# Graph layer: normalized node MLP, edge messages, segment sums, residual add

A Trainium2 kernel in raw Bass, and a series of changes to it. Each change is traced through the code, then its result is given.

The kernel normalizes the node rows, builds the tables u_tab and v_tab with PE, ACT and DVE, and then walks the edges in NG groups of 512. For each group Pool gathers u_tab rows, SP loads a 42-row window of v_tab and the group's local indices, and DVE builds the one-hot tiles hot_t and hot. PE sums rows into s_ps, ACT copies and applies tanh, DVE multiplies with the spread edge basis, and PE reduces the messages into seg_ps, which DVE adds into a window of acc_all. Near the end PE turns finished columns of acc into output slices in y_area, DVE adds them to x_sb, and SP and ACT store them. The engines are ordered by counted semaphores, group g raising the engines' per-group counts to g + 1, and slots rotate by group number; a flag selects a slower general path.

## The inputs

The reference program's inputs, by name, type and shape:

~~~text
x: float32 [6250, 64]
src: int32 [200000]
dst: int32 [200000]
edge_attr_8: float32 [200000, 8]
L0_gnn_pp_W1: float32 [64, 64]
L0_gnn_pp_b1: float32 [64]
L0_gnn_pp_W2: float32 [64, 64]
L0_gnn_pp_b2: float32 [64]
L0_gnn_pi_W1: float32 [128, 64]
L0_gnn_pi_b1: float32 [64]
L0_gnn_pi_W2: float32 [64, 64]
L0_gnn_pi_b2: float32 [64]
L0_gnn_pi_W3: float32 [64, 512]
L0_gnn_ii_W1: float32 [64, 64]
L0_gnn_ii_b1: float32 [64]
L0_gnn_ii_W2: float32 [64, 64]
L0_gnn_ii_b2: float32 [64]
~~~

## The kernel

This version passes the check below. Parts that the changes do not touch are left out, as marked.

~~~python
from contextlib import ExitStack
import numpy as np
import concourse.bass as bass
from concourse import mybir
def program(nc, x, src, dst, edge_attr, pp_W1, pp_b1, pp_W2, pp_b2, pi_W1, pi_b1, pi_W2, pi_b2, pi_W3,
            ii_W1, ii_b1, ii_W2, ii_b2, out, u_tab, v_tab, loc_tab):
    f32, i32, u32, bf16 = mybir.dt.float32, mybir.dt.int32, mybir.dt.uint32, mybir.dt.bfloat16
    ALU, ACT, AX = mybir.AluOpType, mybir.ActivationFunctionType, mybir.AxisListType
    N, D = x.shape
    E, NB = edge_attr.shape
    P = 128
    EPS = 1e-5
    NPP = 50
    NP = N // NPP
    PAIRS = NPP // 2
    CHUNKS = [(q, min(4, PAIRS - q)) for q in range(0, PAIRS, 4)]
    NC = len(CHUNKS)
    HALF = 24
    X_CUTS = [0, 8, 24, 50]
    ON_ACT = (5, 6)
    SHARES = (slice(0, 112), slice(112, NP))
    TILES = 4
    GE = P * TILES
    FULL = E // GE
    PART = (E - FULL * GE) // TILES
    NG = FULL + 1
    RB = 4
    RQ = -(-NG // RB)
    W = P // 3
    BW = 512
    NBLK = -(-N // BW)
    F = NB * D
    FC = F // P
    NBT = TILES * NB
    QT = P // TILES
    UR = 8
    VR = 4
    HR = 4
    BR = 8
    BT = 4
    PIECE = 16
    PIECES = -(-FULL // PIECE)
    LD = 8
    UN = UR
    EARLY = N // 5 * 4
    EPP, LPP = EARLY // NP, (N - EARLY) // NP
    SLICE = 6
    BATCHES = -(-EPP // SLICE)
    LATE_G = NG - 33
    Y_STEP = LATE_G + 6
    LOOP_END = Y_STEP // UN * UN
    TURN = NG - 4
    assert EPP * NP == EARLY and LPP * NP == N - EARLY and LPP == 10 and Y_STEP + 4 * BATCHES < NG + 4
    assert NP * NPP == N and PART * TILES + FULL * GE == E and F == FC * P and NG <= PIECE * PIECES
    assert 3 * NB <= QT == 32 and UN % BR == 0 and 2 * D == P and RQ <= P
    ctx = ExitStack()
    with ctx:
        def sb(name, shape, dt=f32):
            return ctx.enter_context(nc.sbuf_tensor(name, shape, dt))
        def sem(name):
            return ctx.enter_context(nc.semaphore(name))
        def sems(name, n):
            return [sem(f"{name}{i}") for i in range(n)]
        x_sb = sb("x_sb", [NP, NPP * D])
        basis = sb("basis", [P, NG * NBT])
        src_e = sb("src_e", [P, NG * TILES], i32)
        loc_e = sb("loc_e", [P, NG * TILES])
        dst_e = loc_e[:, :].bitcast(i32)
        base_row = sb("base_row", [1, NG], i32)
        acc_all = sb("acc_all", [P, NBLK * BW])
        acc = acc_all[0:D + 1, :]
        ident = sb("ident", [P, P])
        ident_b = sb("ident_b", [P, P], bf16)
        iota_f = sb("iota_f", [P, BW])
        iota_i = sb("iota_i", [P, 2], i32)
        iota_p = sb("iota_p", [P, 3])
        iota_8 = sb("iota_8", [P, 1])
        spread = sb("spread", [P, NB, D], bf16)
# ... lines 79 to 113 left out
        b2row = sb("b2row", [1, D])
        uvw = sb("uvw", [P, 2, P])
        stats = sb("stats", [NP, 7, NPP])
        rowst = sb("rowst", [RQ, 5, RB])
        span1 = sb("span1", [1, 2])
        ones1 = sb("ones1", [1, P])
        zero1 = sb("zero1", [P, 1])
        dst_raw = sb("dst_raw", [RQ, RB, GE], i32)
        loc_rows = sb("loc_rows", [RQ, RB, TILES, P], bf16)
        a_t = acc_all[:, 0:PAIRS * NP]
        def v_part(c):
            start = PAIRS * NP + 12 * D * c if c < 4 else 12 * D * (c - 4)
            return acc_all[0:NP, start:start + 3 * D * CHUNKS[c][1]].bitcast(bf16).rearrange(
                "p (i w d) -> p i w d", w=3, d=D)
        h_t = st_sb[:, :, 0:4 * NP]
        u_out = basis[0:NP, 8 * PIECE * NBT:8 * PIECE * NBT + NPP * D].rearrange("p (i d) -> p i d", d=D)
        v_rest = loc_bc[0:NP].rearrange("p r e -> p (r e)").bitcast(f32).rearrange("p (r i d) -> p r i d", r=2, d=D)
        node_area = o_sb[0:NP, :, :, :].rearrange("p a c e -> p (a c e)")
        xn = node_area[:, 0:NPP * D].rearrange("p (i d) -> p i d", d=D)
        bn = node_area[:, NPP * D:NPP * (D + 6)].rearrange("p (i s) -> p i s", s=6)
        spread_ps = ctx.enter_context(nc.psum_tensor("spread_ps", [P, TILES, FC * P], f32))
        bank = [spread_ps[:, i, :] for i in range(TILES)] + [
            ctx.enter_context(nc.psum_tensor(f"bank{i}", [P, 512], f32))[:, :] for i in range(TILES, 8)]
        s_ps = [bank[4][:, 0:2 * P], bank[5][:, 0:2 * P]]
        z_ps, t_ps = bank[6][:, 0:2 * P], bank[6][:, 2 * P:2 * P + TILES * D]
        seg_ps = bank[7][0:D + 1, 0:W]
        y_area = bank[7][0:NP, 2 * D:2 * D + SLICE * D]
        iota_ps = bank[7][:, D:D + W]
        pick_ps = bank[7][0:3 * W, D + W:D + W + 1]
        blk_ps = bank[7][0:D + 1, :]
        x_in = sems("x_in", len(X_CUTS) - 1)
        w1_in = sem("w1_in")
        w2_in = sem("w2_in")
        weights_in = sem("weights_in")
        padded = sem("padded")
        consts = sem("consts")
        rows_in = sem("rows_in")
        first = sem("first")
        var_made = sem("var_made")
        sq_done = sem("sq_done")
# ... lines 154 to 176 left out
        flag_ready = sem("flag_ready")
        base_read = sem("base_read")
        loc_ps = sem("loc_ps")
        acc_zero = sem("acc_zero")
        held = sem("held")
        ld = sems("ld", LD)
        last_in = sem("last_in")
        cols_in = sem("cols_in")
        u_in = sems("u_in", UR)
        v_in = sems("v_in", VR)
        loc_in = sems("loc_in", VR)
        part1 = sem("part1_")
        part1r = sem("part1r")
        part2 = sem("part2_")
        part3 = sem("part3_")
        loc_ready = sem("loc_ready")
        iota_ready = sem("iota_ready")
        hot_t_ready = sem("hot_t_ready")
        hot_ready = sem("hot_ready")
        s_ready = sem("s_ready")
        st_ready = sem("st_ready")
        turned = sem("turned")
        spread_ready = sem("spread_ready")
        o_ready = sem("o_ready")
        z_ready = sem("z_ready")
        tt_ready = sem("tt_ready")
        t_ps_ready = sem("t_ps_ready")
        t_ready = sem("t_ready")
        seg_ready = sem("seg_ready")
        acc_done = sem("acc_done")
        g_idx = sem("g_idx")
# ... lines 208 to 226 left out
        def nodes_of(c):
            q0, n = CHUNKS[c]
            return slice(2 * q0, 2 * (q0 + n)), 2 * n
        def ld_count(k):
            return 32 * (k // LD + 1)
        N_WEIGHTS = 8
        STEPS = range(NG + 5)
        def slices_of(b):
            return range(SLICE * b, min(SLICE * b + SLICE, EPP))
        def has(g):
            return 0 <= g < NG
        def store_late(eng, b, some):
            cols = slice(b * LPP // 2 * D, (b + 1) * LPP // 2 * D)
            ol = out[EARLY:N, :].rearrange("(p i) d -> p (i d)", i=LPP)
            eng.dma_start(ol[some, cols], x_sb[some, EPP * D:][:, cols]).then_inc(stored, 16)
        @block.sync
        def _(sp):
# ... lines 244 to 253 left out
            def cut_of(k):
                return slice(k * PIECE, min((k + 1) * PIECE, FULL))
            def load_src(k):
                sp.dma_start(src_to[:, cut_of(k), :], ids(src)[:, cut_of(k), :]).then_inc(ld[k % LD], 16)
            def load_basis(k):
                sp.dma_start(bv[:, cut_of(k), :], edges[:, cut_of(k), :]).then_inc(ld[k % LD], 16)
            def load_last():
                sp.dma_start(src_e[0:PART, FULL * TILES:], rest(src)).then_inc(last_in, 16)
                sp.dma_start(basis[0:PART, FULL * NBT:], edge_attr[FULL * GE:E, :].rearrange(
                    "(p j) b -> p (j b)", j=TILES)).then_inc(last_in, 16)
# ... lines 264 to 273 left out
            sp.dma_start(dst_raw[:, 0:RB - 1, :], dst[0:whole * GE].rearrange(
                "(b q e) -> q b e", b=RB - 1, e=GE)).then_inc(rows_in, 16)
            sp.dma_start(dst_raw[0:FULL - whole, RB - 1, :], dst[whole * GE:FULL * GE].rearrange(
                "(q e) -> q e", e=GE)).then_inc(rows_in, 16)
            sp.dma_start(dst_raw[FULL - whole:FULL - whole + 1, RB - 1, 0:E - FULL * GE],
                         dst[FULL * GE:E].rearrange("(q e) -> q e", q=1)).then_inc(rows_in, 16)
            load_basis(0)
            load_src(0)
# ... lines 282 to 290 left out
            def store_v():
                for c in range(NC):
                    i, n = nodes_of(c)
                    if c == 3:
                        sp.wait_ge(loc_made, 1)
                        sp.dma_start(loc_tab.rearrange("(b q) e -> q b e", b=RB),
                                     loc_rows[:, :, :, :].rearrange("q b j p -> q b (j p)")).then_inc(loc_stored, 16)
                    sp.wait_ge(v_ready, c + 1)
                    for some in SHARES:
                        sp.dma_start(v_v[some, i, :], v_part(c)[some].rearrange("p i w d -> p i (w d)")
                                     ).then_inc(v_stored, 16)
                sp.wait_ge(v_stored, 32 * NC)
                sp.wait_ge(loc_stored, 16)
                sp.wait_ge(u_stored, 32 * NC)
            sp.wait_ge(base_read, 1)
            sp.wait_ge(flag_ready, 1)
            is_fast = sp.value_load(fast[0:1, 0:1], min_val=0, max_val=1)
            def load_x():
                sides = [(0, EPP, x[0:EARLY, :]), (EPP, NPP, x[EARLY:N, :])]
                for lo, hi, of in sides:
                    for some in SHARES:
                        sp.dma_start(x_sb[some, lo * D:hi * D], of.rearrange("(p i) d -> p (i d)", i=hi - lo)[some, :]
                                     ).then_inc(x_again, 16)
            oe = out[0:EARLY, :].rearrange("(p i) d -> p (i d)", i=EPP)
            def store_early(lo, hi):
                cols = slice(lo * D, hi * D)
                for some in SHARES:
                    sp.dma_start(oe[some, cols], x_sb[some, cols]).then_inc(stored, 16)
            def store_rest():
                sp.wait_ge(y_ready, BATCHES)
                store_early(4 * SLICE, EPP)
                for b in range(2):
                    sp.wait_ge(y_ready, BATCHES + b + 1)
                    store_late(sp, b, SHARES[0])
                sp.wait_ge(stored, 128)
            with sp.If(is_fast):
                store_v()
                for n in range(NG):
                    if has(n):
                        g = n
                        k = g // PIECE + 2
                        if g % PIECE == 0 and k < PIECES:
                            if k >= LD:
                                sp.wait_ge(part1, k - LD + 1)
                            load_src(k)
                            load_basis(k)
                        if g == (PIECES - 2) * PIECE:
                            load_last()
                        if g == PIECE // 2:
                            load_x()
                        if g == NG - 6:
                            sp.wait_ge(y_ready, 4)
                            store_early(0, 4 * SLICE)
                        start = sp.value_load(base_row[0:1, g:g + 1], min_val=0, max_val=N - W)
                        if g >= VR:
                            sp.wait_ge(hot_t_ready, g - VR + 1)
                        sp.dma_start(loc_bc[0:3 * W, g % VR, :], loc_tab[g:g + 1, :].to_broadcast(
                            [3 * W, GE])).then_inc(loc_in[g % VR], 16)
                        if g >= VR:
                            sp.wait_ge(s_ready, g - VR + 1)
                        sp.dma_start(v_win[:, g % VR, :], v_tab[bass.ds(start, W), :, :].rearrange("n w d -> w n d")
                                     ).then_inc(v_in[g % VR], 16)
                store_rest()
            with sp.Else():
                store_v()
                for k in range(PIECES):
                    if k >= LD:
                        sp.wait_ge(ld[k % LD], ld_count(k - LD))
                    if k >= 2:
                        load_src(k)
                        load_basis(k)
                    sp.dma_start(dst_to[:, cut_of(k), :], ids(dst)[:, cut_of(k), :]).then_inc(cols_in, 16)
                load_last()
                sp.dma_start(dst_e[0:PART, FULL * TILES:], rest(dst)).then_inc(cols_in, 16)
                load_x()
                sp.wait_ge(y_ready, 4)
                store_early(0, 4 * SLICE)
                store_rest()
        @block.gpsimd
        def _(pool):
            nc.gpsimd.memset(w1[:], 0.0)
            nc.gpsimd.memset(dst_raw[:, RB - 1, :], N)
            pool.drain().then_inc(padded, 1)
            nc.gpsimd.memset(ident[:], 0.0)
            pool.drain()
            nc.gpsimd.affine_select(out=ident[:], in_=ident[:], compare_op=ALU.not_equal, fill=1.0, base=0,
                                    pattern=[[-1, P]], channel_multiplier=1)
# ... lines 378 to 380 left out
            nc.gpsimd.iota(iota_i[:, 0:1], pattern=[[0, 1]], base=0, channel_multiplier=1)
            pool.drain().then_inc(consts, 1)
            nc.gpsimd.iota(iota_f[:], pattern=[[1, BW]], base=0, channel_multiplier=0,
                           allow_small_or_imprecise_dtypes=True)
            nc.gpsimd.memset(b_parts[:], 0.0)
            nc.gpsimd.memset(t_sb[:], 1.0)
            nc.gpsimd.memset(basis[:, FULL * NBT:], 0.0)
            nc.gpsimd.memset(src_e[:, FULL * TILES:], 0)
            nc.gpsimd.memset(dst_e[:, FULL * TILES:], N)
            pool.drain().then_inc(consts, 1)
            pool.wait_ge(flag_ready, 1)
            is_fast = pool.value_load(fast[0:1, 0:1], min_val=0, max_val=1)
            with pool.If(is_fast):
                pool.wait_ge(u_stored, 32 * NC)
                for g in range(NG):
                    k = g // PIECE
                    if g == FULL:
                        pool.wait_ge(last_in, 32)
                    if g % PIECE == 0:
                        pool.wait_ge(ld[k % LD], ld_count(k))
                    if g >= UR:
                        pool.wait_ge(s_ready, g - UR + 1)
                    for j in range(TILES):
                        pool.indirect_dma_start(
                            out=u_rows[:, g % UR, j, :], out_offset=None, in_=u_tab[:, :],
                            in_offset=bass.IndirectOffsetOnAxis(
                                ap=src_e[:, g * TILES + j:g * TILES + j + 1].bitcast(u32), axis=0),
                        ).then_inc(u_in[g % UR], 16)
            with pool.Else():
                pool.wait_ge(u_stored, 32 * NC)
                pool.wait_ge(v_stored, 32 * NC)
                v_lines = v_tab.rearrange("n w d -> n (w d)")
                with pool.Fori(0, NG) as g:
                    pool.wait_ge(g_idx, g + 1)
                    pool.sem_inc(held, 1)
                    for j in range(TILES):
                        pool.indirect_dma_start(
                            out=u_rows[:, 0, j, :], out_offset=None, in_=u_tab[:, :],
                            in_offset=bass.IndirectOffsetOnAxis(ap=idx_u[:, j:j + 1].bitcast(u32), axis=0),
                        ).then_inc(g_rows, 16)
                        pool.indirect_dma_start(
                            out=v_rows[:, j, :, :].rearrange("p w d -> p (w d)"), out_offset=None, in_=v_lines,
                            in_offset=bass.IndirectOffsetOnAxis(ap=idx_v[:, j:j + 1].bitcast(u32), axis=0),
                        ).then_inc(g_rows, 16)
        @block.scalar
        def _(act):
# ... lines 427 to 436 left out
            def root(h):
                i = (slice(0, HALF), slice(HALF, NPP))[h]
                act.wait_ge(var_made, h + 1)
                nc.scalar.activation(stats[:, 4, i], stats[:, 3, i], ACT.Sqrt).then_inc(sq_done, 1)
            def norm(c, h):
                act.wait_ge(scales, h + 1)
                i, n = nodes_of(c)
                for k in range(i.start, i.stop):
                    last = nc.scalar.activation(xn[:, k, :], x3[:, k, :], ACT.Identity, bias=stats[:, 6, k:k + 1],
                                                scale=stats[:, 5, k:k + 1])
                last.then_inc(normed_a, 1)
            def relu(c):
                n = CHUNKS[c][1] * NP
                act.wait_ge(ht_ps_ready, c + 1)
                if c >= 2:
                    act.wait_ge(a_ps_ready, c - 1)
                nc.scalar.activation(h_t[:, c % 2, 0:n], bank[c % 2][:, 0:n], ACT.Relu).then_inc(ht_ready, 1)
            def tanh(c):
                q0, n = CHUNKS[c]
                act.wait_ge(a_ps_ready, c + 1)
                nc.scalar.activation(a_t[:, q0 * NP:(q0 + n) * NP], bank[2 + c % 2][:, 0:n * NP], ACT.Tanh,
                                     bias=b1col[:, 0:1]).then_inc(a_ready, 1)
# ... lines 459 to 483 left out
            def v_one(c):
                n = 2 * CHUNKS[c][1]
                act.wait_ge(v_ps_ready, c + 1)
                nc.scalar.copy(v_part(c)[:, :, 0, :],
                               bank[c % 4][0:NP, 0:n * D].rearrange("p (i d) -> p i d", d=D)).then_inc(v_first, 1)
            def v_two(c):
                n = 2 * CHUNKS[c][1]
                act.wait_ge(v_rested, c + 1)
                nc.scalar.copy(v_part(c)[:, :, 1, :], v_rest[:, c % 2, 0:n, :]).then_inc(v_second, 1)
            def places(b):
                return nc.scalar.activation(loc_rows[:, b, :, :].rearrange("q a (j e) -> q a j e", j=TILES),
                                            dst_raw[:, b, :].rearrange("q (a e j) -> q a j e", a=TILES, j=TILES),
                                            ACT.Identity, bias=rowst[:, 4, b:b + 1])
            act.wait_ge(rows_done, 1)
            for c in range(NC + 1):
# ... lines 499 to 504 left out
                if c == RB - 1:
                    act.drain().then_inc(loc_made, 1)
                if c == 1:
                    act.wait_ge(wprep_pe, 4)
# ... lines 509 to 514 left out
            act.wait_ge(v_stored, 32 * NC)
            nc.scalar.copy(acc, zero1[0:D + 1, 0:1].to_broadcast([D + 1, NBLK * BW])).then_inc(acc_zero, 1)
            act.wait_ge(flag_ready, 1)
            is_fast = act.value_load(fast[0:1, 0:1], min_val=0, max_val=1)
            def tanh_z(r):
                return nc.scalar.activation(tt_sb[:, r, :], z_ps, ACT.Tanh, bias=z_bias[:, 0:1])
            def copy_t(r):
                return nc.scalar.copy(t_sb[:, r, :, 0:D].rearrange("p (h q) c -> p q h c", h=2),
                                      t_ps.rearrange("p (q h c) -> p q h c", q=2, h=2))
# ... lines 524 to 531 left out
            def make_s(n):
                act.wait_ge(s_ready, n + 1)
                if has(n - 2):
                    act.wait_ge(o_ready, n - 1)
                copy_st(n % 2).then_inc(st_ready, 1)
            def make_t(g):
                act.wait_ge(z_ready, g + 1)
                if g >= 2:
                    act.wait_ge(t_ps_ready, g - 1)
                tanh_z(g % 2).then_inc(tt_ready, 1)
                act.wait_ge(t_ps_ready, g + 1)
                if g >= 2:
                    act.wait_ge(seg_ready, g - 1)
                copy_t(g % 2).then_inc(t_ready, 1)
            def store_rest():
                for b in range(2):
                    act.wait_ge(y_ready, BATCHES + b + 1)
                    store_late(act, b, SHARES[1])
# ... lines 550 to 558 left out
            with act.Else():
                with act.Fori(0, NG) as g:
                    act.wait_ge(g_ps, g + 1)
                    copy_st(0)
                    act.drain().then_inc(g_st, 1)
                    act.wait_ge(g_z, g + 1)
                    tanh_z(0).then_inc(g_tt, 1)
# ... lines 566 to 569 left out
        def _(dve):
            x3 = x_sb[:, :].rearrange("p (i d) -> p i d", d=D)
            def bn_stats(i):
                for k in i:
                    last = nc.vector.bn_stats(bn[:, k, :], x3[:, k, :])
                return last
# ... lines 576 to 588 left out
            def scale(h):
                i = (slice(0, HALF), slice(HALF, NPP))[h]
                dve.wait_ge(sq_done, h + 1)
                nc.vector.reciprocal(stats[:, 5, i], stats[:, 4, i])
                dve.drain()
                nc.vector.scalar_tensor_tensor(out=stats[:, 6, i], in0=stats[:, 0, i], scalar=-1.0,
                                               in1=stats[:, 5, i], op0=ALU.mult, op1=ALU.mult).then_inc(scales, 1)
# ... lines 596 to 603 left out
            def u_copy(c):
                i, n = nodes_of(c)
                dve.wait_ge(u_ps_ready, c + 1)
                nc.vector.tensor_copy(u_out[:, i, :], bank[4 + c % 2][0:NP, 0:n * D].rearrange(
                    "p (i d) -> p i d", d=D)).then_inc(u_ready, 1)
# ... lines 609 to 656 left out
            nc.vector.tensor_scalar(spread[:], iota_f[:, 0:NB].unsqueeze(2).to_broadcast([P, NB, D]),
                                    iota_8[:, 0:1], None, ALU.is_equal).then_inc(made, 1)
            u_copy(4)
            u_copy(5)
# ... lines 661 to 668 left out
            dve.drain()
            nc.vector.tensor_scalar(fast[:], span1[:, 0:1], float(W), None, ALU.is_lt).then_inc(flag_ready, 1)
            nc.vector.tensor_copy(base_row[:], bank[2][0:1, 0:NG]).then_inc(base_read, 1)
            dve.wait_ge(flag_ready, 1)
            is_fast = dve.value_load(fast[0:1, 0:1], min_val=0, max_val=1)
            def v_less(c):
                n = 2 * CHUNKS[c][1]
                dve.wait_ge(v_first, c + 1)
                if c >= 2:
                    dve.wait_ge(v_ready, c - 1)
                nc.vector.tensor_tensor(v_rest[:, c % 2, 0:n, :], bank[c % 4][0:NP, 0:n * D].rearrange(
                    "p (i d) -> p i d", d=D), v_part(c)[:, :, 0, :], ALU.subtract).then_inc(v_rested, 1)
            def v_three(c):
                n = 2 * CHUNKS[c][1]
                dve.wait_ge(v_second, c + 1)
                nc.vector.tensor_tensor(v_part(c)[:, :, 2, :], v_rest[:, c % 2, 0:n, :], v_part(c)[:, :, 1, :],
                                        ALU.subtract).then_inc(v_ready, 1)
# ... lines 686 to 690 left out
            def products(r):
                return nc.vector.tensor_tensor(
                    o_sb[:, r, :, :].rearrange("p c (j e) -> p j c e", j=TILES),
                    st_sb[:, r, :].rearrange("p (j e) -> p j e", j=TILES).unsqueeze(2).to_broadcast(
                        [P, TILES, FC, P]),
                    spread_ps[:, :, :].rearrange("p j (c e) -> p j c e", c=FC), ALU.mult)
            def span_of(k):
                return min(PIECE, NG - k * PIECE)
            def parts_of(k):
                return b_parts[:, k % 2 * PIECE:k % 2 * PIECE + span_of(k), :, :]
            def rest_of(k):
                return b_rest[:, 0:span_of(k), :, :]
            def basis_of(k):
                return basis[:, k * PIECE * NBT:(k * PIECE + span_of(k)) * NBT].rearrange(
                    "p (g t b) -> p g t b", t=TILES, b=NB)
            def split_first(k):
                dve.wait_ge(ld[k % LD], ld_count(k))
                if k == PIECES - 1:
                    dve.wait_ge(last_in, 32)
                if k >= 2:
                    dve.wait_ge(turned, (k - 1) * (PIECE // BT))
                nc.vector.tensor_copy(parts_of(k)[:, :, :, 0:NB], basis_of(k)).then_inc(part1, 1)
            def split_less(k):
                dve.wait_ge(part1, k + 1)
                nc.vector.tensor_tensor(rest_of(k), basis_of(k), parts_of(k)[:, :, :, 0:NB], ALU.subtract
                                        ).then_inc(part1r, 1)
            def split_second(k):
                dve.wait_ge(part1r, k + 1)
                nc.vector.tensor_copy(parts_of(k)[:, :, :, NB:2 * NB], rest_of(k)).then_inc(part2, 1)
            def split_third(k):
                dve.wait_ge(part2, k + 1)
                nc.vector.tensor_tensor(parts_of(k)[:, :, :, 2 * NB:3 * NB], rest_of(k),
                                        parts_of(k)[:, :, :, NB:2 * NB], ALU.subtract).then_inc(part3, 1)
            def turn(m):
                g = m * BT
                dve.wait_ge(part3, g // PIECE + 1)
                if g >= BR:
                    dve.wait_ge(spread_ready, g - BR + BT)
                nc.vector.transpose(
                    bt_sb[:, g % BR:g % BR + BT, :].rearrange("p g e -> p (g e)"),
                    b_parts[:, g % (2 * PIECE):g % (2 * PIECE) + BT, :, :].rearrange("p g t q -> p (g t q)")
                ).then_inc(turned, 1)
            def places():
                dve.wait_ge(loc_ps, 1)
                for a in range(TILES):
                    last = nc.vector.tensor_copy(loc_e[:, :].rearrange("p (g a) -> p a g", a=TILES)[:, a],
                                                 bank[4 + a][:, 0:NG])
                last.then_inc(loc_ready, 1)
            def iotas():
                dve.wait_ge(loc_ready, 1)
                nc.vector.tensor_copy(pick_ps, iota_p[0:3 * W, 0:1])
                nc.vector.tensor_copy(iota_ps, iota_f[:, 0:W])
                dve.drain().then_inc(iota_ready, 1)
            def pick_t(g):
                dve.wait_ge(loc_in[g % VR], 16 * (g // VR + 1))
                if g >= 2:
                    dve.wait_ge(s_ready, g - 1)
                nc.vector.tensor_tensor(hot_t[:, g % 2, :], loc_bc[0:3 * W, g % VR, :],
                                        pick_ps.to_broadcast([3 * W, GE]), ALU.is_equal).then_inc(hot_t_ready, 1)
            def add_early(b):
                cols = slice(slices_of(b).start * D, slices_of(b).stop * D)
                dve.wait_ge(y_ps, b + 1)
                nc.vector.tensor_tensor(x_sb[:, cols], x_sb[:, cols], y_area[:, 0:len(slices_of(b)) * D], ALU.add
                                        ).then_inc(y_ready, 1)
            def add_late():
                for b in range(2):
                    cols = slice((EPP + b * LPP // 2) * D, (EPP + (b + 1) * LPP // 2) * D)
                    dve.wait_ge(y_ps, BATCHES + b + 1)
                    nc.vector.tensor_tensor(x_sb[:, cols], x_sb[:, cols], bank[b][0:NP, 0:LPP // 2 * D], ALU.add
                                            ).then_inc(y_ready, 1)
            with dve.If(is_fast):
                split_first(0)
                split_less(0)
                split_second(0)
                split_third(0)
                turn(0)
                places()
                iotas()
                dve.wait_ge(iota_ready, 1)
                pick_t(0)
                for n in STEPS:
                    if n == 4:
                        dve.wait_ge(acc_zero, 1)
                    if has(n - 4):
                        g = n - 4
                        start = dve.value_load(base_row[0:1, g:g + 1], min_val=EARLY if g >= LATE_G else 0,
                                               max_val=N - W)
                        window = acc_all[0:D + 1, bass.ds(start, W)]
                        if g >= 1:
                            dve.wait_ge(acc_done, g)
                        dve.wait_ge(seg_ready, g + 1)
                    if has(n + 1):
                        pick_t(n + 1)
                    if has(n - 2):
                        r = n - 2
                        if r >= HR:
                            dve.wait_ge(seg_ready, r - HR + 1)
                        nc.vector.tensor_tensor(
                            hot[:, r % HR, :, :],
                            loc_e[:, r * TILES:(r + 1) * TILES].unsqueeze(2).to_broadcast([P, TILES, W]),
                            iota_ps.unsqueeze(1).to_broadcast([P, TILES, W]),
                            ALU.is_equal).then_inc(hot_ready, 1)
                    if has(n - 4):
                        nc.vector.tensor_tensor(window, window, seg_ps, ALU.add).then_inc(acc_done, 1)
                    b = (n - Y_STEP) // 4 - 1
                    if n >= Y_STEP + 4 and n % 4 == Y_STEP % 4 and b < BATCHES:
                        dve.wait_ge(x_again, 64)
                        add_early(b)
                    k = n // PIECE + 1
                    if k < PIECES:
                        if n % PIECE == 6:
                            split_first(k)
                        if n % PIECE == 8:
                            split_less(k)
                        if n % PIECE == 10:
                            split_second(k)
                        if n % PIECE == 12:
                            split_third(k)
                    if n % BT == 2 and has(n + 2):
                        turn((n + 2) // BT)
                    if has(n - 1):
                        g = n - 1
                        dve.wait_ge(st_ready, g + 1)
                        if g >= 2:
                            dve.wait_ge(z_ready, g - 1)
                        dve.wait_ge(spread_ready, g + 1)
                        products(g % 2).then_inc(o_ready, 1)
                add_late()
            with dve.Else():
                for k in range(PIECES - LD, PIECES):
# ... lines 821 to 824 left out
                dve.sem_inc(g_seg, 1)
                with dve.Fori(0, NG) as g:
                    nc.vector.tensor_copy(idx_u[:], src_e[:, bass.ds(g * TILES, TILES)])
                    nc.vector.tensor_copy(dcur[:], dst_e[:, bass.ds(g * TILES, TILES)])
                    for a in range(TILES):
                        for j in range(TILES):
                            nc.vector.tensor_copy(dhot[QT * j:QT * (j + 1), a:a + 1],
                                                  dst_e[QT * a:QT * (a + 1), bass.ds(g * TILES + j, 1)])
                    values = basis[:, bass.ds(g * NBT, NBT)].rearrange("p (t b) -> p t b", b=NB)
                    parts = b_parts[:, 0, :, :]
                    left = b_rest[:, 0, :, :]
                    nc.vector.tensor_copy(parts[:, :, 0:NB], values)
                    dve.drain()
                    nc.vector.tensor_scalar(idx_v[:], dcur[:], float(N - 1), None, ALU.min).then_inc(g_idx, 1)
                    nc.vector.tensor_tensor(left, values, parts[:, :, 0:NB], ALU.subtract)
                    dve.drain()
# ... lines 841 to 855 left out
                    with dve.Fori(0, NBLK) as blk:
# ... lines 857 to 866 left out
                        dve.drain()
                dve.drain().then_inc(acc_ready, 1)
                dve.wait_ge(x_again, 64)
                for b in range(BATCHES):
# ... lines 871 to 873 left out
        def _(pe):
            TWICE = (slice(0, D), slice(D, P))
            def transposes(c):
# ... lines 877 to 879 left out
                else:
                    pe.wait_ge(normed_v, len([k for k in range(c) if k not in ON_ACT]) + 1)
                if c >= 2:
                    pe.wait_ge(ht_ready, c - 1)
# ... lines 884 to 905 left out
            def u_rows_of(c):
                pe.wait_ge(a_ready, c + 1)
                if c == 0:
                    pe.wait_ge(wprep_act, 3)
                if c >= 2:
                    pe.wait_ge(u_ready, c - 1)
                layer2(c, 0, bank[4 + c % 2]).then_inc(u_ps_ready, 1)
            def v_rows_of(c):
                if c >= 4:
                    pe.wait_ge(v_rested, c - 3)
                layer2(c, 1, bank[c % 4]).then_inc(v_ps_ready, 1)
            def warm(n):
                for _ in range(n):
                    nc.tensor.matmul(bank[7][:, 0:P], ident[:], ident[:], start=True, stop=True)
# ... lines 920 to 993 left out
            is_fast = pe.value_load(fast[0:1, 0:1], min_val=0, max_val=1)
            def has_group(n, u, lag, first, last_pass):
                if first:
                    return u >= lag
                return not last_pass or n + u - lag < NG
            def sum_v(u):
                for q in range(2):
                    for j in range(2):
                        tile = 2 * q + j
                        nc.tensor.matmul(
                            s_ps[u % 2][TWICE[j], q * P:(q + 1) * P].rearrange("k (a e) -> k a e", a=TILES),
                            v_win[:, u % VR, :],
                            hot_t[:, u % 2, :].rearrange("w (a t e) -> w t a e", a=TILES, t=TILES)[:, tile],
                            start=(q == 0), stop=False)
            def place_rows(rows, r, alone):
                for q in range(2):
                    last = nc.tensor.matmul(s_ps[r][:, q * P:(q + 1) * P],
                                            rows[:, 2 * q:2 * q + 2, :].rearrange("p j k -> p (j k)"), ident[:],
                                            start=alone and q == 0, stop=(q == 1))
                return last
# ... lines 1014 to 1021 left out
            def z_group(r):
                for c in range(FC):
                    for h in range(2):
                        last = nc.tensor.matmul(z_ps[h * D:(h + 1) * D, 0:2 * P], g_sb[:, c, :],
                                                o_sb[:, r, c, 2 * h * P:(2 * h + 2) * P],
                                                start=(c == 0), stop=(c == FC - 1))
                return last
            def t_transposes(r):
                for q in range(2):
                    last = nc.tensor.transpose(t_ps[:, q * P:(q + 1) * P], tt_sb[:, r, q * P:(q + 1) * P], ident[:])
                return last
            early = acc[:, 0:EARLY].rearrange("c (p i) -> c i p", i=EPP)
            late = acc[:, EARLY:N].rearrange("c (p i) -> c i p", i=LPP)
            def y_slice(to, sums):
                for part in (slice(0, D), slice(D, NP)):
                    last = nc.tensor.matmul(to[part, :], sums[:, part], w_out[:], start=True, stop=True)
                return last
            def y_early(b, r):
                i = slices_of(b)
                for k in i[2 * r:2 * r + 2]:
                    last = y_slice(y_area[:, (k - i.start) * D:(k - i.start + 1) * D], early[:, k, :])
                    if k == i.stop - 1:
                        last.then_inc(y_ps, 1)
            def y_late():
                for b in range(2):
                    for i in range(LPP // 2):
                        last = y_slice(bank[b][0:NP, i * D:(i + 1) * D], late[:, b * LPP // 2 + i, :])
                    last.then_inc(y_ps, 1)
            def step(n, u, first, last_pass):
                def of(lag):
                    return has_group(n, u, lag, first, last_pass)
                def seen(lag, more=0):
                    return n + (u - lag + 1 + more)
                def newest():
                    pe.wait_ge(v_in[u % VR], n * (16 // VR) + 16 * (u // VR + 1))
                    pe.wait_ge(hot_t_ready, seen(0))
                    if of(2):
                        pe.wait_ge(st_ready, seen(2))
                    sum_v(u)
                    pe.wait_ge(u_in[u], n * (64 // UR) + 64)
                    place_rows(u_rows[:, u, :, :], u % 2, False).then_inc(s_ready, 1)
                turned_step = last_pass and n + u >= TURN
                if of(0) and not turned_step:
                    newest()
                if of(1):
                    if (u - 1) % BT == 0:
                        pe.wait_ge(turned, (n >> 2) + ((u - 1) // BT + 1))
                    if of(2):
                        pe.wait_ge(o_ready, seen(2))
                    spread_basis((u - 1) % BR).then_inc(spread_ready, 1)
                if of(2):
                    pe.wait_ge(o_ready, seen(2))
                    if of(3):
                        pe.wait_ge(t_ready, seen(3))
                    z_group(u % 2).then_inc(z_ready, 1)
                if of(3):
                    pe.wait_ge(t_ready, seen(3))
                    if first and u == 3:
                        pe.wait_ge(hot_ready, seen(3, 1))
                    pe.wait_ge(hot_ready, seen(3))
                    if of(4):
                        pe.wait_ge(acc_done, seen(4))
                    if last_pass:
                        b, r = divmod(n + u - Y_STEP, 4)
                        if r == 0 and 1 <= b <= BATCHES:
                            pe.wait_ge(y_ready, b)
                        if 0 <= b < BATCHES:
                            y_early(b, r)
                    for j in range(TILES):
                        last = nc.tensor.matmul(seg_ps, t_sb[:, (u - 3) % 2, j, :], hot[:, (u - 3) % HR, j, :],
                                                start=(j == 0), stop=(j == TILES - 1))
                    last.then_inc(seg_ready, 1)
                if of(2):
                    pe.wait_ge(tt_ready, seen(2))
                    t_transposes(u % 2).then_inc(t_ps_ready, 1)
                if of(0) and turned_step:
                    newest()
            with pe.If(is_fast):
                pe.wait_ge(loc_ready, 1)
                for u in range(UN):
                    step(0, u, True, False)
                with pe.Fori(UN, LOOP_END, UN) as n:
                    for u in range(UN):
                        step(n, u, False, False)
                for n in range(LOOP_END, NG + 5, UN):
                    for u in range(UN):
                        step(n, u, False, True)
                pe.wait_ge(acc_done, NG)
                y_late()
            with pe.Else():
                with pe.Fori(0, NG) as g:
                    pe.wait_ge(g_s, g + 1)
                    place_rows(s_sb, 0, True).then_inc(g_ps, 1)
                    pe.wait_ge(g_turned, g + 1)
                    spread_basis(0).then_inc(g_spread, 1)
# ... lines 1117 to 1135 left out
NAMES = ["x", "src", "dst", "edge_attr_8"] + ["L0_gnn_" + n for n in (
    "pp_W1", "pp_b1", "pp_W2", "pp_b2", "pi_W1", "pi_b1", "pi_W2", "pi_b2", "pi_W3", "ii_W1", "ii_b1", "ii_W2",
    "ii_b2")]
def kernel(**inputs):
# ... lines 1140 to 1143 left out
    aps = [nc.dram_tensor(n, arrays[n].shape, mybir.dt.from_np(arrays[n].dtype), kind="ExternalInput").ap()
# ... lines 1145 to 1147 left out
    out = nc.dram_tensor("out", (n_nodes, d), f32, kind="ExternalOutput").ap()
    u_tab = nc.dram_tensor("u_tab", (n_nodes, d), f32).ap()
    v_tab = nc.dram_tensor("v_tab", (n_nodes, 3, d), mybir.dt.bfloat16).ap()
    loc_tab = nc.dram_tensor("loc_tab", (392, 512), mybir.dt.bfloat16).ap()
# ... lines 1152 to 1155 left out
~~~

## The check

Each version is built for the chip and then run in the instruction-level simulator with its race detector on. The run must end, and the outputs must be finite and agree with the reference within bounds. A version can fail by a data race (a PSUM bank conflict among them), a semaphore race, a deadlock, NaN or inf, wrong values, a read of memory that it has not written, or a refusal by the build. The simulator fills memory that was never written with NaN and refuses most reads of bytes that still belong to an earlier tile.

## Change 1, to the kernel above

~~~diff
--- before.py
+++ after.py
@@ -44,7 +44,7 @@
     UN = UR
     EARLY = N // 5 * 4
     EPP, LPP = EARLY // NP, (N - EARLY) // NP
-    SLICE = 6
+    SLICE = 7
     BATCHES = -(-EPP // SLICE)
     LATE_G = NG - 33
     Y_STEP = LATE_G + 6
@@ -137,10 +137,10 @@
         s_ps = [bank[4][:, 0:2 * P], bank[5][:, 0:2 * P]]
         z_ps, t_ps = bank[6][:, 0:2 * P], bank[6][:, 2 * P:2 * P + TILES * D]
         seg_ps = bank[7][0:D + 1, 0:W]
-        y_area = bank[7][0:NP, 2 * D:2 * D + SLICE * D]
-        iota_ps = bank[7][:, D:D + W]
-        pick_ps = bank[7][0:3 * W, D + W:D + W + 1]
+        y_area = bank[7][0:NP, D:D + SLICE * D]
         blk_ps = bank[7][0:D + 1, :]
+        iota_ps = bank[5][:, 2 * P:2 * P + W]
+        pick_ps = bank[5][0:3 * W, 2 * P + 64:2 * P + 65]
         x_in = sems("x_in", len(X_CUTS) - 1)
         w1_in = sem("w1_in")
         w2_in = sem("w2_in")
@@ -738,15 +738,13 @@
                 last.then_inc(loc_ready, 1)
             def iotas():
                 dve.wait_ge(loc_ready, 1)
-                nc.vector.tensor_copy(pick_ps, iota_p[0:3 * W, 0:1])
-                nc.vector.tensor_copy(iota_ps, iota_f[:, 0:W])
-                dve.drain().then_inc(iota_ready, 1)
+                nc.vector.tensor_copy(iota_ps, iota_f[:, 0:W]).then_inc(iota_ready, 1)
             def pick_t(g):
                 dve.wait_ge(loc_in[g % VR], 16 * (g // VR + 1))
                 if g >= 2:
                     dve.wait_ge(s_ready, g - 1)
-                nc.vector.tensor_tensor(hot_t[:, g % 2, :], loc_bc[0:3 * W, g % VR, :],
-                                        pick_ps.to_broadcast([3 * W, GE]), ALU.is_equal).then_inc(hot_t_ready, 1)
+                nc.vector.tensor_scalar(hot_t[:, g % 2, :], loc_bc[0:3 * W, g % VR, :], iota_p[0:3 * W, 0:1], None,
+                                        ALU.is_equal).then_inc(hot_t_ready, 1)
             def add_early(b):
                 cols = slice(slices_of(b).start * D, slices_of(b).stop * D)
                 dve.wait_ge(y_ps, b + 1)
@@ -766,7 +764,6 @@
                 turn(0)
                 places()
                 iotas()
-                dve.wait_ge(iota_ready, 1)
                 pick_t(0)
                 for n in STEPS:
                     if n == 4:
@@ -779,18 +776,6 @@
                         if g >= 1:
                             dve.wait_ge(acc_done, g)
                         dve.wait_ge(seg_ready, g + 1)
-                    if has(n + 1):
-                        pick_t(n + 1)
-                    if has(n - 2):
-                        r = n - 2
-                        if r >= HR:
-                            dve.wait_ge(seg_ready, r - HR + 1)
-                        nc.vector.tensor_tensor(
-                            hot[:, r % HR, :, :],
-                            loc_e[:, r * TILES:(r + 1) * TILES].unsqueeze(2).to_broadcast([P, TILES, W]),
-                            iota_ps.unsqueeze(1).to_broadcast([P, TILES, W]),
-                            ALU.is_equal).then_inc(hot_ready, 1)
-                    if has(n - 4):
                         nc.vector.tensor_tensor(window, window, seg_ps, ALU.add).then_inc(acc_done, 1)
                     b = (n - Y_STEP) // 4 - 1
                     if n >= Y_STEP + 4 and n % 4 == Y_STEP % 4 and b < BATCHES:
@@ -808,6 +793,19 @@
                             split_third(k)
                     if n % BT == 2 and has(n + 2):
                         turn((n + 2) // BT)
+                    if has(n + 1):
+                        pick_t(n + 1)
+                    if has(n - 2):
+                        g = n - 2
+                        if g == 0:
+                            dve.wait_ge(iota_ready, 1)
+                        if g >= HR:
+                            dve.wait_ge(seg_ready, g - HR + 1)
+                        nc.vector.tensor_tensor(
+                            hot[:, g % HR, :, :],
+                            loc_e[:, g * TILES:(g + 1) * TILES].unsqueeze(2).to_broadcast([P, TILES, W]),
+                            iota_ps.unsqueeze(1).to_broadcast([P, TILES, W]),
+                            ALU.is_equal).then_inc(hot_ready, 1)
                     if has(n - 1):
                         g = n - 1
                         dve.wait_ge(st_ready, g + 1)
@@ -1076,8 +1074,6 @@
                     z_group(u % 2).then_inc(z_ready, 1)
                 if of(3):
                     pe.wait_ge(t_ready, seen(3))
-                    if first and u == 3:
-                        pe.wait_ge(hot_ready, seen(3, 1))
                     pe.wait_ge(hot_ready, seen(3))
                     if of(4):
                         pe.wait_ge(acc_done, seen(4))
~~~

The change widens SLICE to 7, moves y_area within bank[7] and iota_ps to bank[5], lets pick_t compare against iota_p, builds hot later in the step, and drops a first-pass hot_ready wait. Two things are to be checked: whether DVE's accesses to iota_ps never coincide with PE's writes of s_ps[1] in bank[5], and whether the seven-slice y_area stays inside bank[7] and clear of seg_ps.

`iota_ps` now occupies columns 256 to 297 of bank[5], whose columns 0 to 255 are `s_ps[1]`. PE's write of group 1 needs hot_t_ready 2, raised by `pick_t(1)`, queued behind the copy into `iota_ps`. Group 3 needs hot_t_ready 4, but the hot build for group 0 stands after `pick_t(3)` in step 2, so nothing keeps that write off the build's read.

`y_area` spans columns 64 to 511, seven slices of 64, and `seg_ps` columns 0 to 41. It fits and is clear.

ACT meets the bank even earlier. `make_s(1)` waits s_ready 2 and runs `copy_st(1)`, which empties `s_ps[1]`. In step 2 DVE's `pick_t(3)` waits that same s_ready 2, and the newest ACT count DVE has awaited is st_ready 1, in step 1. The hot build then reads `iota_ps` while ACT may be reading bank[5]. The Trainium skill's PSUM page counts two engines' reads of one bank and quadrant as a collision, whatever the columns. PE's group 3 waits st_ready 2, so the ACT conflict comes first.

Verdict: it fails with a data race.

Result: the version failed with a data race.

~~~text
PsumBankConflict: PSUM bank conflict (core 0): DVE READ(bank5) and the earlier Activation READ(bank5) both use PSUM bank 5, partitions 0-31, and nothing orders them: the earlier instruction is Activation instruction #65 and engine DVE is only synchronized with Activation instructions through #63. Two engines may not access one 2048-byte PSUM bank within the same 32-partition quadrant at the same time, reads included and whether or not their bytes overlap (here partitions 0-63 on Activation and 0-127 on DVE): the bank is one single-ported RAM per partition and the hardware does not arbitrate. On trn2 the NEFF runs to completion and NRT reports TRAINIUM_NC_ERROR_TYPE_PSUM_COLLISION (NRT_EXEC_COMPLETED_WITH_ERR, code 1004), a colliding read can return corrupted data and a colliding Activation or DVE write is mostly dropped; measured for every pairing of a PE write, an Activation read or write and a DVE read or write in one block, clean across quadrants and across banks. Order the two with a semaphore wait, or put them on different banks. (neuron-cc's scheduler fences such pairs, in a pass concourse does not run; Tile serializes the accesses to each PSUM bank.)
[cut]
~~~

## Change 2, to the kernel above

~~~diff
--- before.py
+++ after.py
@@ -139,7 +139,6 @@
         seg_ps = bank[7][0:D + 1, 0:W]
         y_area = bank[7][0:NP, 2 * D:2 * D + SLICE * D]
         iota_ps = bank[7][:, D:D + W]
-        pick_ps = bank[7][0:3 * W, D + W:D + W + 1]
         blk_ps = bank[7][0:D + 1, :]
         x_in = sems("x_in", len(X_CUTS) - 1)
         w1_in = sem("w1_in")
@@ -738,15 +737,14 @@
                 last.then_inc(loc_ready, 1)
             def iotas():
                 dve.wait_ge(loc_ready, 1)
-                nc.vector.tensor_copy(pick_ps, iota_p[0:3 * W, 0:1])
                 nc.vector.tensor_copy(iota_ps, iota_f[:, 0:W])
                 dve.drain().then_inc(iota_ready, 1)
             def pick_t(g):
                 dve.wait_ge(loc_in[g % VR], 16 * (g // VR + 1))
                 if g >= 2:
                     dve.wait_ge(s_ready, g - 1)
-                nc.vector.tensor_tensor(hot_t[:, g % 2, :], loc_bc[0:3 * W, g % VR, :],
-                                        pick_ps.to_broadcast([3 * W, GE]), ALU.is_equal).then_inc(hot_t_ready, 1)
+                nc.vector.tensor_scalar(hot_t[:, g % 2, :], loc_bc[0:3 * W, g % VR, :], iota_p[0:3 * W, 0:1], None,
+                                        ALU.is_equal).then_inc(hot_t_ready, 1)
             def add_early(b):
                 cols = slice(slices_of(b).start * D, slices_of(b).stop * D)
                 dve.wait_ge(y_ps, b + 1)
@@ -766,7 +764,6 @@
                 turn(0)
                 places()
                 iotas()
-                dve.wait_ge(iota_ready, 1)
                 pick_t(0)
                 for n in STEPS:
                     if n == 4:
@@ -779,8 +776,6 @@
                         if g >= 1:
                             dve.wait_ge(acc_done, g)
                         dve.wait_ge(seg_ready, g + 1)
-                    if has(n + 1):
-                        pick_t(n + 1)
                     if has(n - 2):
                         r = n - 2
                         if r >= HR:
@@ -808,6 +803,8 @@
                             split_third(k)
                     if n % BT == 2 and has(n + 2):
                         turn((n + 2) // BT)
+                    if has(n + 1):
+                        pick_t(n + 1)
                     if has(n - 1):
                         g = n - 1
                         dve.wait_ge(st_ready, g + 1)
~~~

The change removes pick_ps, has pick_t compare loc_bc with iota_p through tensor_scalar, issues pick_t later in each step, and drops DVE's wait on iota_ready. Two things are to be checked: whether iota_ps is completely written before the first hot build reads it, and whether the later pick_t still raises hot_t_ready without DVE and PE waiting on each other.

`iotas()` still runs before the loop: it waits loc_ready, copies `iota_f[:, 0:W]` into `iota_ps`, and issues `dve.drain().then_inc(iota_ready, 1)`. A drain waits for the engine to go fully idle (the Trainium skill, PSUM page). The first hot build stands behind it on DVE's queue, in step 2, so the columns are complete without the dropped wait. `pick_t` reads `iota_p` in SBUF and no longer touches bank[7].

`pick_t(n + 1)` now follows the window add of step n and precedes `products`. It needs s_ready n, raised in PE step n - 1. Ahead of it DVE awaits seg_ready n - 3, also PE step n - 1, and in a `turn` step spread_ready n - 2, from PE step n - 2. PE step n - 1 in turn asks for hot_t_ready n, o_ready n - 2 and acc_done n - 4, all raised in DVE step n - 1 or before. PE takes hot_t_ready n + 2 only in step n + 1, so every wait points backwards. The s_ready n wait also shows that PE has finished with group n - 1, the previous user of the `hot_t` slot.

Verdict: it passes the check.

Result: the version passed the check.

## Change 3, on top of change 2

~~~diff
--- before.py
+++ after.py
@@ -137,8 +137,7 @@
         s_ps = [bank[4][:, 0:2 * P], bank[5][:, 0:2 * P]]
         z_ps, t_ps = bank[6][:, 0:2 * P], bank[6][:, 2 * P:2 * P + TILES * D]
         seg_ps = bank[7][0:D + 1, 0:W]
-        y_area = bank[7][0:NP, 2 * D:2 * D + SLICE * D]
-        iota_ps = bank[7][:, D:D + W]
+        y_area = bank[7][0:NP, D:D + SLICE * D]
         blk_ps = bank[7][0:D + 1, :]
         x_in = sems("x_in", len(X_CUTS) - 1)
         w1_in = sem("w1_in")
@@ -189,7 +188,6 @@
         part2 = sem("part2_")
         part3 = sem("part3_")
         loc_ready = sem("loc_ready")
-        iota_ready = sem("iota_ready")
         hot_t_ready = sem("hot_t_ready")
         hot_ready = sem("hot_ready")
         s_ready = sem("s_ready")
@@ -735,10 +733,6 @@
                     last = nc.vector.tensor_copy(loc_e[:, :].rearrange("p (g a) -> p a g", a=TILES)[:, a],
                                                  bank[4 + a][:, 0:NG])
                 last.then_inc(loc_ready, 1)
-            def iotas():
-                dve.wait_ge(loc_ready, 1)
-                nc.vector.tensor_copy(iota_ps, iota_f[:, 0:W])
-                dve.drain().then_inc(iota_ready, 1)
             def pick_t(g):
                 dve.wait_ge(loc_in[g % VR], 16 * (g // VR + 1))
                 if g >= 2:
@@ -763,7 +757,6 @@
                 split_third(0)
                 turn(0)
                 places()
-                iotas()
                 pick_t(0)
                 for n in STEPS:
                     if n == 4:
@@ -776,16 +769,6 @@
                         if g >= 1:
                             dve.wait_ge(acc_done, g)
                         dve.wait_ge(seg_ready, g + 1)
-                    if has(n - 2):
-                        r = n - 2
-                        if r >= HR:
-                            dve.wait_ge(seg_ready, r - HR + 1)
-                        nc.vector.tensor_tensor(
-                            hot[:, r % HR, :, :],
-                            loc_e[:, r * TILES:(r + 1) * TILES].unsqueeze(2).to_broadcast([P, TILES, W]),
-                            iota_ps.unsqueeze(1).to_broadcast([P, TILES, W]),
-                            ALU.is_equal).then_inc(hot_ready, 1)
-                    if has(n - 4):
                         nc.vector.tensor_tensor(window, window, seg_ps, ALU.add).then_inc(acc_done, 1)
                     b = (n - Y_STEP) // 4 - 1
                     if n >= Y_STEP + 4 and n % 4 == Y_STEP % 4 and b < BATCHES:
@@ -805,6 +788,17 @@
                         turn((n + 2) // BT)
                     if has(n + 1):
                         pick_t(n + 1)
+                    if has(n - 2):
+                        g = n - 2
+                        if g == 0:
+                            dve.wait_ge(loc_ready, 1)
+                        if g >= HR:
+                            dve.wait_ge(seg_ready, g - HR + 1)
+                        nc.vector.tensor_tensor(
+                            hot[:, g % HR, :, :],
+                            loc_e[:, g * TILES:(g + 1) * TILES].unsqueeze(2).to_broadcast([P, TILES, W]),
+                            iota_f[:, 0:W].unsqueeze(1).to_broadcast([P, TILES, W]),
+                            ALU.is_equal).then_inc(hot_ready, 1)
                     if has(n - 1):
                         g = n - 1
                         dve.wait_ge(st_ready, g + 1)
@@ -1073,8 +1067,6 @@
                     z_group(u % 2).then_inc(z_ready, 1)
                 if of(3):
                     pe.wait_ge(t_ready, seen(3))
-                    if first and u == 3:
-                        pe.wait_ge(hot_ready, seen(3, 1))
                     pe.wait_ge(hot_ready, seen(3))
                     if of(4):
                         pe.wait_ge(acc_done, seen(4))
~~~

The change removes iota_ps, compares loc_e with iota_f in SBUF, builds hot after pick_t, shifts y_area down to column D, and drops the first-pass extra hot_ready wait. Two things are to be checked: whether PE's writes to seg_ps and y_area stay apart from DVE's reads of bank[7], and whether the moved hot build sees a complete loc_e and raises hot_ready without a circular wait.

With `iota_f` read from SBUF, DVE's bank[7] reads in the loop are `seg_ps` (columns 0 to 41) in the window add and `y_area` (columns 64 to 447) in `add_early`. The add of group g waits seg_ready g + 1, and PE waits `acc_done, seen(4)` before its next `y_early` and `seg_ps` matmuls. `add_early(b)` runs in step Y_STEP + 4(b + 1), after that step's seg_ready wait, and PE's step of the same number waits y_ready b + 1 before writing. The two engines alternate on the bank. The dropped wait for hot_ready 2 kept the second build's read of bank[7] ahead of the first `seg_ps` write, and that read is now in SBUF.

`places()` raises loc_ready with its last copy, and the build waits for it at g == 0. The build of group n - 2 in DVE step n follows s_ready n and seg_ready n - 3, both from PE step n - 1. That PE step asks hot_ready for no more than n - 3, and PE takes hot_ready n - 1 in step n + 1. No circle closes. Reuse of a `hot` slot waits seg_ready g - 3, which covers group g - 4.

Verdict: it passes the check.

Result: the version passed the check.

## Change 4, on top of change 3

~~~diff
--- before.py
+++ after.py
@@ -44,7 +44,7 @@
     UN = UR
     EARLY = N // 5 * 4
     EPP, LPP = EARLY // NP, (N - EARLY) // NP
-    SLICE = 6
+    SLICE = 7
     BATCHES = -(-EPP // SLICE)
     LATE_G = NG - 33
     Y_STEP = LATE_G + 6
@@ -1067,6 +1067,8 @@
                     z_group(u % 2).then_inc(z_ready, 1)
                 if of(3):
                     pe.wait_ge(t_ready, seen(3))
+                    if first and u == 3:
+                        pe.wait_ge(hot_ready, seen(3, 1))
                     pe.wait_ge(hot_ready, seen(3))
                     if of(4):
                         pe.wait_ge(acc_done, seen(4))
~~~

The change raises SLICE from 6 to 7 and restores PE's wait for one further hot_ready count before the first seg_ps group. Two things are to be checked: whether DVE can reach the second hot build without needing the seg_ready that PE is holding back, and whether y_area and the batches of y_early, add_early and store_early cover all EPP slices within bank[7].

`seen(3, 1)` at n = 0 and u = 3 is 2, so PE holds its first `seg_ps` group until the hot builds of groups 0 and 1 are done. DVE makes the second in step 3. There `has(n - 4)` is false, so no seg_ready is awaited, and g = 1 is below HR = 4. Before it stand `pick_t(4)`, which needs s_ready 3 from PE step 2, and `products(1)` of step 2, which needs spread_ready 2 from PE step 2. DVE first asks for seg_ready in step 4. The restored wait is met without the count PE holds back.

The asserts give NPP - LPP = 40 for EPP, so BATCHES is 6: five batches of seven slices and one of five. `y_area` runs from column 64 to 64 + 448 = 512, the exact end of bank[7]. `y_early` takes `i[2 * r:2 * r + 2]` for r = 0 to 3, up to eight slices, and raises y_ps once per batch. `store_early(0, 4 * SLICE)` stores slices 0 to 27 after y_ready 4, and `store_rest` stores 28 to 39 after y_ready 6. The last `add_early` is in step Y_STEP + 24 = NG - 3, inside the loop.

Verdict: it passes the check.

Result: the version passed the check.

## Change 5, to the kernel above

~~~diff
--- before.py
+++ after.py
@@ -48,9 +48,12 @@
     BATCHES = -(-EPP // SLICE)
     LATE_G = NG - 33
     Y_STEP = LATE_G + 6
-    LOOP_END = Y_STEP // UN * UN
+    SIDE = (320, 334, 347, 358)
+    SIDE_FROM, SIDE_ROWS = 12, 6
+    LOOP_END = SIDE[0] // UN * UN
     TURN = NG - 4
     assert EPP * NP == EARLY and LPP * NP == N - EARLY and LPP == 10 and Y_STEP + 4 * BATCHES < NG + 4
+    assert all(SIDE_FROM * SIDE_ROWS + (k + 1) * GE <= SIDE_ROWS * g for k, g in enumerate(SIDE)) and SIDE[-1] < FULL
     assert NP * NPP == N and PART * TILES + FULL * GE == E and F == FC * P and NG <= PIECE * PIECES
     assert 3 * NB <= QT == 32 and UN % BR == 0 and 2 * D == P and RQ <= P
     ctx = ExitStack()
@@ -120,6 +123,8 @@
         zero1 = sb("zero1", [P, 1])
         dst_raw = sb("dst_raw", [RQ, RB, GE], i32)
         loc_rows = sb("loc_rows", [RQ, RB, TILES, P], bf16)
+        side_u = basis[:, 0:len(SIDE) * TILES * D].rearrange("p (s j d) -> p s j d", j=TILES, d=D)
+        side_src = dst_raw[0:1, :, :]
         a_t = acc_all[:, 0:PAIRS * NP]
         def v_part(c):
             start = PAIRS * NP + 12 * D * c if c < 4 else 12 * D * (c - 4)
@@ -183,6 +188,8 @@
         last_in = sem("last_in")
         cols_in = sem("cols_in")
         u_in = sems("u_in", UR)
+        side_src_in = sem("side_src_in")
+        side_in = sems("side_in", len(SIDE))
         v_in = sems("v_in", VR)
         loc_in = sems("loc_in", VR)
         part1 = sem("part1_")
@@ -323,11 +330,32 @@
                     sp.wait_ge(y_ready, BATCHES + b + 1)
                     store_late(sp, b, SHARES[0])
                 sp.wait_ge(stored, 128)
+            def load_side_src():
+                for s, g in enumerate(SIDE):
+                    sp.dma_start(side_src[:, s, :], src[g * GE:(g + 1) * GE].rearrange("(a e) -> a e", a=1)
+                                 ).then_inc(side_src_in, 16)
+            def starts_of(g):
+                return nc.values_load_multi_w_load_instructions(
+                    base_row[0:1, g:min(g + UN, NG)], [mybir.EngineType.SP], min_val=0, max_val=N - W)[1]
+            def side_rows(r, n):
+                s, e = divmod(r, GE)
+                if r == 0:
+                    sp.wait_ge(side_src_in, 16 * len(SIDE))
+                    sp.wait_ge(part1r, len(SIDE) * TILES * D // (PIECE * NBT))
+                rows = nc.values_load_multi_w_load_instructions(
+                    side_src[0:1, s, e:e + n], [mybir.EngineType.SP], min_val=0, max_val=N - 1,
+                    skip_runtime_bounds_check_because="src holds rows of x, as for the gathers")[1]
+                for i, at in enumerate(rows):
+                    p, j = divmod(e + i, TILES)
+                    sp.dma_start(side_u[p:p + 1, s, j, :], u_tab[bass.ds(at, 1), :]).then_inc(side_in[s], 16)
             with sp.If(is_fast):
                 store_v()
+                load_side_src()
                 for n in range(NG):
                     if has(n):
                         g = n
+                        if g % UN == 0:
+                            starts = starts_of(g)
                         k = g // PIECE + 2
                         if g % PIECE == 0 and k < PIECES:
                             if k >= LD:
@@ -341,7 +369,7 @@
                         if g == NG - 6:
                             sp.wait_ge(y_ready, 4)
                             store_early(0, 4 * SLICE)
-                        start = sp.value_load(base_row[0:1, g:g + 1], min_val=0, max_val=N - W)
+                        start = starts[g % UN]
                         if g >= VR:
                             sp.wait_ge(hot_t_ready, g - VR + 1)
                         sp.dma_start(loc_bc[0:3 * W, g % VR, :], loc_tab[g:g + 1, :].to_broadcast(
@@ -350,6 +378,12 @@
                             sp.wait_ge(s_ready, g - VR + 1)
                         sp.dma_start(v_win[:, g % VR, :], v_tab[bass.ds(start, W), :, :].rearrange("n w d -> w n d")
                                      ).then_inc(v_in[g % VR], 16)
+                        r = (g - SIDE_FROM) * SIDE_ROWS
+                        end = min(r + SIDE_ROWS, len(SIDE) * GE)
+                        while 0 <= r < end:
+                            cut = min(end, (r // GE + 1) * GE)
+                            side_rows(r, cut - r)
+                            r = cut
                 store_rest()
             with sp.Else():
                 store_v()
@@ -400,7 +434,7 @@
                         pool.wait_ge(ld[k % LD], ld_count(k))
                     if g >= UR:
                         pool.wait_ge(s_ready, g - UR + 1)
-                    for j in range(TILES):
+                    for j in range(0 if g in SIDE else TILES):
                         pool.indirect_dma_start(
                             out=u_rows[:, g % UR, j, :], out_offset=None, in_=u_tab[:, :],
                             in_offset=bass.IndirectOffsetOnAxis(
@@ -1058,8 +1092,15 @@
                     if of(2):
                         pe.wait_ge(st_ready, seen(2))
                     sum_v(u)
-                    pe.wait_ge(u_in[u], n * (64 // UR) + 64)
-                    place_rows(u_rows[:, u, :, :], u % 2, False).then_inc(s_ready, 1)
+                    if last_pass and n + u in SIDE:
+                        s = SIDE.index(n + u)
+                        pe.wait_ge(side_in[s], 16 * GE)
+                        rows = side_u[:, s, :, :]
+                    else:
+                        aside = len([g for g in SIDE if g % UR == u and g < n + u]) if last_pass else 0
+                        pe.wait_ge(u_in[u], n * (64 // UR) + (64 - 64 * aside))
+                        rows = u_rows[:, u, :, :]
+                    place_rows(rows, u % 2, False).then_inc(s_ready, 1)
                 turned_step = last_pass and n + u >= TURN
                 if of(0) and not turned_step:
                     newest()
~~~

The change fetches the u_tab rows of four SIDE groups with SP row copies into side_u, a view of basis, instead of Pool gathers, and loads window starts eight at a time. Two things are to be checked: whether all DVE reads of the basis columns under side_u finish before the first row copy writes them, and whether PE's u_in thresholds match the increments left after the skipped gathers.

`side_u` covers 4 * 4 * 64 = 1024 columns of `basis`. With NB = 8 a piece has 512, so these are pieces 0 and 1. `split_less(k)` is the later of the two DVE reads of a piece, behind part1, and raises part1r. At r == 0 SP waits part1r 1024 // 512 = 2 before the first row copy. Both reads are then over. SP gets there at g = 12, after loading that group, while `split_less(1)` stands in DVE step 8 and needs groups through 9, so SP starves nobody.

The groups 320, 334, 347 and 358 use slots 0, 6, 3 and 6. Pool adds 64 to its slot's `u_in` for every group outside SIDE, and PE subtracts 64 for each earlier SIDE group of its slot. Group 328 waits 8 * 328 + 64 - 64 = 2624 = 41 * 64: 40 gathered groups through 312 and its own. Since LOOP_END is 320, every SIDE group falls in the unrolled last pass, where n is a number.

A SIDE group waits 16 * 512 on `side_in[s]`, all of its rows; the last row is issued at g = 353, before 358. The indices in `dst_raw` arrive after `store_v()`, which awaited loc_made.

Verdict: it passes the check.

Result: the version passed the check.

## Change 6, on top of change 2

~~~diff
--- before.py
+++ after.py
@@ -764,6 +764,7 @@
                 turn(0)
                 places()
                 iotas()
+                dve.wait_ge(iota_ready, 1)
                 pick_t(0)
                 for n in STEPS:
                     if n == 4:
@@ -805,6 +806,17 @@
                         turn((n + 2) // BT)
                     if has(n + 1):
                         pick_t(n + 1)
+                    if has(n - 2):
+                        g = n - 2
+                        if g == 0:
+                            dve.wait_ge(loc_ready, 1)
+                        if g >= HR:
+                            dve.wait_ge(seg_ready, g - HR + 1)
+                        nc.vector.tensor_tensor(
+                            hot[:, g % HR, :, :],
+                            loc_e[:, g * TILES:(g + 1) * TILES].unsqueeze(2).to_broadcast([P, TILES, W]),
+                            iota_f[:, 0:W].unsqueeze(1).to_broadcast([P, TILES, W]),
+                            ALU.is_equal).then_inc(hot_ready, 1)
                     if has(n - 1):
                         g = n - 1
                         dve.wait_ge(st_ready, g + 1)
@@ -1073,8 +1085,6 @@
                     z_group(u % 2).then_inc(z_ready, 1)
                 if of(3):
                     pe.wait_ge(t_ready, seen(3))
-                    if first and u == 3:
-                        pe.wait_ge(hot_ready, seen(3, 1))
                     pe.wait_ge(hot_ready, seen(3))
                     if of(4):
                         pe.wait_ge(acc_done, seen(4))
~~~

The change adds a second build of hot, from iota_f, after pick_t, keeps the build from iota_ps, restores the iota_ready wait, and drops PE's first-pass extra hot_ready wait. Two things are to be checked: whether the hot_ready count PE awaits means that group's hot slot is complete and no longer being written, and whether reads of iota_ps stay apart from PE's seg_ps writes in bank[7].

Both builds in step n write `hot[g % HR]` for g = n - 2 and each raises hot_ready. At n = 2 the build from `iota_ps` brings the count to 1, and the one from `iota_f` writes slot 0 again. PE's `hot_ready, seen(3)` is 1 for group 0, so the count is met with the second write still to come.

DVE does not order the two writes either. Between them stand `turn(1)`, waiting part3 1, and `pick_t(3)`, waiting `loc_in` and s_ready 2; the second build adds loc_ready. PE raises s_ready 2 after hot_t_ready 2, which reaches back only to `pick_t(1)` in DVE step 0. No wait covers the first build's completion, so the second write to `hot` races with it. The bytes agree, so this pair alone would not change the data.

The bank[7] place is a second fault. Without the wait for hot_ready 2, PE may write `seg_ps` in its step 3 while DVE step 3 reads `iota_ps` for group 1, a collision that can corrupt the read on a chip. The write race is in DVE step 2 and is met first.

Verdict: it fails with a data race.

Result: the version failed with a data race.

~~~text
RaceCondition: Single-core race (core 0)
WRITE(hot) without proper synchronization with prior op WRITE(hot) which is DVE instruction #135, but this WRITE is only synchronized with DVE instructions through #132.
Prior Instruction I-17219 : DVE TensorTensor out=[dt.float32@hot_set:[[672, 128], [1, 168]]] in=[dt.float32@loc_e_set:[[1564, 128], [1, 4], [0, 42]], dt.float32@bank7_set+64:[[512, 128], [0, 4], [1, 42]]] op=AluOpType.is_equal  update:S[hot_ready]++1
Current Instruction I-17226 : DVE TensorTensor wait:S[loc_ready]>=1 out=[dt.float32@hot_set:[[672, 128], [1, 168]]] in=[dt.float32@loc_e_set:[[1564, 128], [1, 4], [0, 42]], dt.float32@iota_f_set:[[512, 128], [0, 4], [1, 42]]] op=AluOpType.is_equal  update:S[hot_ready]++1
~~~

## Change 7, on top of change 2

~~~diff
--- before.py
+++ after.py
@@ -139,6 +139,7 @@
         seg_ps = bank[7][0:D + 1, 0:W]
         y_area = bank[7][0:NP, 2 * D:2 * D + SLICE * D]
         iota_ps = bank[7][:, D:D + W]
+        pick_ps = bank[7][0:3 * W, D + W:D + W + 1]
         blk_ps = bank[7][0:D + 1, :]
         x_in = sems("x_in", len(X_CUTS) - 1)
         w1_in = sem("w1_in")
@@ -737,6 +738,7 @@
                 last.then_inc(loc_ready, 1)
             def iotas():
                 dve.wait_ge(loc_ready, 1)
+                nc.vector.tensor_copy(pick_ps, iota_p[0:3 * W, 0:1])
                 nc.vector.tensor_copy(iota_ps, iota_f[:, 0:W])
                 dve.drain().then_inc(iota_ready, 1)
             def pick_t(g):
@@ -764,6 +766,7 @@
                 turn(0)
                 places()
                 iotas()
+                dve.wait_ge(iota_ready, 1)
                 pick_t(0)
                 for n in STEPS:
                     if n == 4:
@@ -776,6 +779,8 @@
                         if g >= 1:
                             dve.wait_ge(acc_done, g)
                         dve.wait_ge(seg_ready, g + 1)
+                    if has(n + 1):
+                        pick_t(n + 1)
                     if has(n - 2):
                         r = n - 2
                         if r >= HR:
@@ -803,8 +808,6 @@
                             split_third(k)
                     if n % BT == 2 and has(n + 2):
                         turn((n + 2) // BT)
-                    if has(n + 1):
-                        pick_t(n + 1)
                     if has(n - 1):
                         g = n - 1
                         dve.wait_ge(st_ready, g + 1)
~~~

The change restores pick_ps and its copy in iotas(), restores the iota_ready wait, and moves pick_t back before the hot build, while pick_t still compares against iota_p. Two things are to be checked: whether the writes of pick_ps and iota_ps in bank[7] stay clear of other accesses to that bank, and whether the earlier pick_t overwrites a hot_t slot only after PE has finished reading it.

`iotas()` writes `pick_ps`, column 106 of partitions 0 to 125, and `iota_ps`, columns 64 to 105, both in bank[7]. It first waits loc_ready, raised by the last copy of `places()`, which reads that bank as `bank[4 + a]`. The drain then raises iota_ready, and DVE waits for it before `pick_t(0)`. In the step loop PE first writes bank[7] in step 3, after `hot_ready, seen(3, 1)`, a count of 2; both of those builds follow the iota_ready wait. The setup writes are over before PE enters. `seg_ps` keeps columns 0 to 41 and `y_area` starts at 128. `pick_t` compares with `iota_p`, so `pick_ps` feeds nothing there.

`pick_t(n + 1)` writes `hot_t[:, (n + 1) % 2, :]`, last read by `sum_v` for group n - 1. It waits `s_ready, g - 1` = n, which PE raises on the last matmul of `place_rows`, issued behind that `sum_v`; matmuls complete in program order (the Trainium skill, PSUM page). The slot is free. That s_ready comes from PE step n - 1, while PE asks for this step's acc_done n - 3 only in step n, so moving `pick_t` ahead of the window add closes no circle.

Verdict: it passes the check.

Result: the version passed the check.

## Change 8, on top of change 3

~~~diff
--- before.py
+++ after.py
@@ -44,7 +44,7 @@
     UN = UR
     EARLY = N // 5 * 4
     EPP, LPP = EARLY // NP, (N - EARLY) // NP
-    SLICE = 6
+    SLICE = 7
     BATCHES = -(-EPP // SLICE)
     LATE_G = NG - 33
     Y_STEP = LATE_G + 6
@@ -139,6 +139,8 @@
         seg_ps = bank[7][0:D + 1, 0:W]
         y_area = bank[7][0:NP, D:D + SLICE * D]
         blk_ps = bank[7][0:D + 1, :]
+        iota_ps = bank[5][:, 2 * P:2 * P + W]
+        pick_ps = bank[5][0:3 * W, 2 * P + 64:2 * P + 65]
         x_in = sems("x_in", len(X_CUTS) - 1)
         w1_in = sem("w1_in")
         w2_in = sem("w2_in")
~~~

The change raises SLICE from 6 to 7 and defines iota_ps and pick_ps as views of bank[5]. Two things are to be checked: whether the seven-slice y_area fits in bank[7] beside seg_ps with the batches covering every early slice before store_early, and whether the new views leave the use of bank[5] for s_ps[1] free of conflicting accesses.

`y_area` is `bank[7][0:NP, D:D + SLICE * D]`, now columns 64 to 511, and `seg_ps` has 0 to 41, so the area ends exactly with the 512-column bank. EPP is 40, which gives BATCHES = 6. `y_early` spreads a batch over r = 0 to 3 as 2, 2, 2 and 1 slices, and the last batch of five as 2, 2 and 1; y_ps rises at `i.stop - 1`, once per batch. PE waits y_ready b at r == 0 before it overwrites the area. DVE's last `add_early` is in step Y_STEP + 24 = NG - 3. SP stores slices 0 to 27 after y_ready 4, which four batches of seven have filled, and 28 to 39 after y_ready 6.

The two new lines slice bank[5] at columns 256 to 297 and column 320, inside its 512. In the version it starts from, `pick_t` reads `iota_p`, the hot build reads `iota_f[:, 0:W]`, and `iotas()` is gone. A slice only makes an access pattern and issues no instruction. Bank[5] therefore sees the same accesses to `s_ps[1]` under the same s_ready and st_ready waits.

Verdict: it passes the check.

Result: the version passed the check.
